# Two graph layers: normalised aggregation, then spectral diffusion over one dense matrix

A Trainium2 kernel in raw Bass, and a series of changes to it. Each change is traced through the code, then its result is given.

The kernel streams a dense 8192 by 8192 matrix as 512 by 512 chunks through eight `raw` slots. "T" items feed the aggregation product, "A" items the spectral product into `part`, and "Z" items the final product. Scalar writes the rounded half `hi`, the vector engine or GpSimd writes the remainder `lo`, and the tensor engine multiplies from four `hi`/`lo` slots. `BODY` is a schedule of 32 items, run 14 times between a head and `LAST_BODY`; in it the vector engine adds each spectral part into `spec` and, together with scalar, normalises a feature block. Ordering between engines comes from counted semaphores, among them `s_hi`, `s_lo` and `s_lo_pool` for the splits, `s_half` for finished halves, `s_added` for `spec` adds, and `s_y` for a new `y_hi`/`y_lo`.

## The inputs

The reference program's inputs, by name, type and shape:

~~~text
x: float32 [8192, 128]
adj: float32 [8192, 8192]
L0_gnn_kernel: float32 [128, 128]
L0_gnn_bias: float32 [128]
L0_gnn_beta: float32 [8192]
L1_gnn_edge_index: int32 [2, 100]
L1_gnn_L: float32 [2, 2]
L1_gnn_mass: float32 [8192]
L1_gnn_evals0: float32 [64]
L1_gnn_evals1: float32 [128]
L1_gnn_diffusion_time: float32 [2, 128]
~~~

## The kernel

This version passes the check below.

~~~python
from contextlib import ExitStack
import concourse.bass as bass
from concourse import mybir
F32 = mybir.dt.float32
F32R = mybir.dt.float32r
ALU = mybir.AluOpType
ACT = mybir.ActivationFunctionType
AX = mybir.AxisListType
P = 128
N = 8192
F = 128
W = 512
TILES = N // P
BLOCKS = N // W
SUB = W // P
CHUNK = SUB * W
HALF = CHUNK // 2
RAW = 8
SPLIT = 4
LEAD = 3
HELD = 2
EPS = 1e-5
LATER = RAW - HELD - LEAD
BODY = [("A", c) for c in range(HELD)]
for i in range(BLOCKS - LEAD - HELD):
    BODY += [("A", HELD + i), ("T", LEAD + i)] if HELD + i < BLOCKS - LATER else [("T", LEAD + i)]
BODY += [("A", c) for c in range(BLOCKS - LEAD, BLOCKS - LATER)]
BODY += [("T", t) for t in range(BLOCKS - HELD, BLOCKS)]
BODY += [("A", BLOCKS - 3), ("T", 0), ("A", BLOCKS - 2), ("A", BLOCKS - 1)] + [("T", t) for t in range(1, LEAD)]
LAST_BODY = [("A", c) for c in range(HELD)]
for i in range(BLOCKS - LEAD - HELD):
    LAST_BODY += [None if i < LEAD else ("A", HELD + i - LEAD), ("T", LEAD + i)]
LAST_BODY += [("T", t) for t in range(BLOCKS - HELD, BLOCKS)]
LAST_BODY += [("A", c) for c in range(BLOCKS - (RAW - HELD), BLOCKS)]
assert BODY.index(("T", BLOCKS - HELD)) == LAST_BODY.index(("T", BLOCKS - HELD)) and len(LAST_BODY) == len(BODY)
L = len(BODY)
assert L == 2 * BLOCKS and BODY.index(("T", BLOCKS - HELD)) + RAW == L and L % RAW == 0
GAP_HEAD = RAW - HELD - LEAD
HEAD = BLOCKS + GAP_HEAD + LEAD
PASSES = BLOCKS - 2
LAST = HEAD + PASSES * L
TAIL = LAST + L
FINAL = TAIL + BLOCKS
ITEMS = [("T", t) for t in range(BLOCKS)] + [None] * GAP_HEAD + [("T", t) for t in range(LEAD)]
ITEMS += BODY * PASSES + LAST_BODY
ITEMS += [("A", c) for c in range(BLOCKS)] + [("Z", g) for g in range(BLOCKS * BLOCKS)]
def is_loaded(n):
    return ITEMS[n] is not None and not (ITEMS[n][0] == "A" and ITEMS[n][1] < HELD)
def is_turned(item):
    return item[0] == "T" and item[1] >= BLOCKS - HELD
LOADS = [sum(is_loaded(n) for n in range(at % RAW, at + 1, RAW)) for at in range(len(ITEMS))]
def running(marks):
    counts, count = [], 0
    for mark in marks:
        count += bool(mark)
        counts.append(count)
    return counts
STEPS = running(item is not None and item[0] == "T" and not is_turned(item) for item in ITEMS)
GPSIMD_LOW = {("A", c) for c in (2, 14, 15)}
BY_GPSIMD = [h == 1 and n < TAIL and ITEMS[n] in GPSIMD_LOW for n in range(len(ITEMS)) for h in range(2)]
LOW_GPSIMD = running(BY_GPSIMD)
LOW_VECTOR = running(ITEMS[u // 2] is not None and not BY_GPSIMD[u] for u in range(len(BY_GPSIMD)))
def missing_after(n):
    count = 0
    while n + 1 + count < len(ITEMS) and ITEMS[n + 1 + count] is None:
        count += 1
    return count
def build(nc, adj_t, adj_n, x_tiles, x_blocks, beta_mass, gnn_kernel, bias, evals0, evals1, times, x1_store, out):
    with ExitStack() as ctx:
        def sb(name, shape, dt=F32):
            return ctx.enter_context(nc.sbuf_tensor(name, shape, dt))
        def pb(name, shape):
            return ctx.enter_context(nc.psum_tensor(name, shape, F32))
        def sem(name):
            return ctx.enter_context(nc.semaphore(name))
        raw = sb("raw", [P, RAW, CHUNK])
        hi = sb("hi", [P, SPLIT, HALF], F32R)
        lo = sb("lo", [P, SPLIT, HALF], F32R)
        w_hi = sb("w_hi", [P, TILES * F], F32R)
        w_lo = sb("w_lo", [P, TILES * F], F32R)
        spec = sb("spec", [P, N])
        y_hi = sb("y_hi", [P, W], F32R)
        y_lo = sb("y_lo", [P, W], F32R)
        xi = sb("xi", [P, W])
        work = sb("work", [P, W])
        rows = sb("rows", [P, 2 * W])
        held_sums = sb("held_sums", [P, SUB, HELD])
        unused = sb("unused", [P, W], mybir.dt.bfloat16)
        k_sb = sb("k_sb", [P, F])
        bias_sb = sb("bias_sb", [P, F])
        ident = sb("ident", [P, P])
        ones = sb("ones", [P, 1])
        t_sb = sb("t_sb", [P, 2])
        bm = sb("bm", [P, 2 * SUB])
        e0 = xi[:, 0:TILES]
        e1 = xi[:, TILES:TILES + P]
        deg = sb("deg", [P, SUB])
        deg_held = sb("deg_held", [P, SUB])
        inv = sb("inv", [P, SUB])
        stats = sb("stats", [P, SUB, 6])
        mean = sb("mean", [P, SUB])
        gap = sb("gap", [P, SUB])
        var = sb("var", [P, SUB])
        root = sb("root", [P, SUB])
        quot = sb("quot", [P, SUB])
        rstd = sb("rstd", [P, SUB])
        shift = sb("shift", [P, SUB])
        res_t = spec[:, 0:2 * W].rearrange("p (b w) -> p b w", b=2)
        x1_in = spec[:, 2 * W:4 * W].rearrange("p (b w) -> p b w", b=2)
        fin = spec[:, 4 * W:6 * W].rearrange("p (b w) -> p b w", b=2)
        acc = pb("acc", [P, W])
        part = pb("part", [P, 2, W])
        turned = pb("turned", [P, 4, W])
        kout = pb("kout", [P, W])
        degp = turned[:, 3, 0:SUB]
        acc_end = [acc, kout]
        s_raw = [sem(f"s_raw{i}") for i in range(RAW)]
        s_hi = sem("s_hi")
        s_lo = sem("s_lo")
        s_lo_pool = sem("s_lo_pool")
        s_half = sem("s_half")
        s_rows = sem("s_rows")
        s_x = [sem(f"s_quarter{i}") for i in range(4)]
        s_whi = sem("s_whi")
        s_wlo = sem("s_wlo")
        s_zero = sem("s_zero")
        s_deg = sem("s_deg")
        s_share = sem("s_share")
        s_held = sem("s_held")
        s_xb = sem("s_xb")
        s_turn = sem("s_turn")
        s_evals = sem("s_evals")
        s_const = sem("s_const")
        s_ones = sem("s_ones")
        s_ident = sem("s_ident")
        s_negt = sem("s_negt")
        s_exp = sem("s_exp")
        s_xi = sem("s_xi")
        s_diag = sem("s_diag")
        s_agg = sem("s_agg")
        s_aggc = sem("s_aggc")
        s_kout = sem("s_kout")
        s_dve = sem("s_dve")
        s_var = sem("s_var")
        s_root = sem("s_root")
        s_y = sem("s_y")
        s_x1 = sem("s_x1")
        s_added = sem("s_added")
        s_norm = sem("s_norm")
        s_xn = sem("s_xn")
        s_yhi = sem("s_yhi")
        s_coef = sem("s_coef")
        s_zt = sem("s_zt")
        s_zhi = sem("s_zhi")
        s_zlo = sem("s_zlo")
        s_res = sem("s_res")
        s_rt = sem("s_rt")
        s_x1in = [sem("s_x1in0"), sem("s_x1in1")]
        s_sum = sem("s_sum")
        s_fin = sem("s_fin")
        s_out = sem("s_out")
        CONSTS = 3
        CHAIN = 11
        CHAIN_END = 8
        FEATURES_AT = BODY.index(("T", 0)) - 1
        CHAIN_AT = L - 4, L - 3, L - 2
        BIAS_AT = FEATURES_AT
        TURN_AT, SUM_AT, ROOT_AT, OUT_AT = 3, 6, 8, 11
        Z_TURN, Z_SPLIT = 11, 14
        out_blocks = out.rearrange("(b k p) f -> b p k f", k=SUB, p=P)
        block = ctx.enter_context(nc.Block())
        def landed(eng, q, m):
            per_pass = 0 if isinstance(m, int) else LOADS[q + L] - LOADS[q]
            eng.wait_ge(s_raw[q % RAW], m * (16 * per_pass) + 16 * LOADS[q])
        def halves(q, m, h):
            return m * (2 * L) + 2 * q + h + 1
        def turns(q, m, h):
            count = sum(item is not None and is_turned(item) for item in ITEMS[:q])
            return m * (2 * HELD) + 2 * count + h + 1
        def wait_low(eng, q, m, h):
            u = 2 * q + h
            done, counts = (s_lo_pool, LOW_GPSIMD) if BY_GPSIMD[u] else (s_lo, LOW_VECTOR)
            per_pass = 0 if isinstance(m, int) else counts[u + 2 * L] - counts[u]
            eng.wait_ge(done, m * per_pass + counts[u])
        def step_for(q, h):
            return 1 + (2 * missing_after(q) if h else 0)
        @block.sync
        def _(sp):
            def load(src, index, q, m):
                in_loop = not isinstance(m, int)
                before = (q + L if in_loop else q) - RAW
                while before >= 0 and ITEMS[before] is None:
                    before -= RAW
                if before >= 0:
                    u = 2 * before + 1
                    if ITEMS[before][0] == "T":
                        done, count, per_pass = s_rows, 2 * STEPS[before], 2 * (BLOCKS - HELD)
                    elif BY_GPSIMD[u]:
                        done, count, per_pass = s_lo_pool, LOW_GPSIMD[u], len(GPSIMD_LOW)
                    elif before < TAIL:
                        done, count, per_pass = s_lo, LOW_VECTOR[u], 2 * L - len(GPSIMD_LOW)
                    else:
                        done, count, per_pass = s_lo, LOW_VECTOR[u], 2 * L
                    sp.wait_ge(done, m * per_pass + count - per_pass if in_loop else count)
                sp.dma_start(raw[:, q % RAW, :], src[bass.ds(index, 1), :, :].rearrange("a p n -> p (a n)"))\
                  .then_inc(s_raw[q % RAW], 16)
            def load_step(t, block_at, q, m):
                if t < BLOCKS - HELD:
                    load(adj_t, block_at + t + HELD, q, m)
                else:
                    load(adj_n, block_at + t + HELD - BLOCKS, q, m)
            for n in range(HEAD):
                if n < 4:
                    quarter = slice(n * N // 4, (n + 1) * N // 4)
                    sp.dma_start(spec[:, quarter], x_tiles[:, quarter]).then_inc(s_x[n], 16)
                if ITEMS[n] is not None:
                    load_step(ITEMS[n][1], BLOCKS * (n >= BLOCKS), n, 0)
            def one_pass(order, q0, m, block_at):
                for q, item in enumerate(order):
                    if item is None:
                        continue
                    kind, t = item
                    if kind == "A":
                        if t >= HELD:
                            load(adj_n, block_at + t, q0 + q, m)
                    else:
                        load_step(t, block_at + (BLOCKS if t >= LEAD else 2 * BLOCKS), q0 + q, m)
            one_pass(BODY, HEAD, 0, 0)
            with sp.Fori(1, PASSES) as m:
                one_pass(BODY, HEAD, m, m * BLOCKS)
            one_pass(LAST_BODY, LAST, 0, PASSES * BLOCKS)
            for c in range(HELD, BLOCKS):
                load(adj_n, (BLOCKS - 1) * BLOCKS + c, TAIL + c, 0)
            def final(q0, m, first):
                for g in range(BLOCKS):
                    load(adj_t, m * (2 * BLOCKS) + first + g, q0 + g, m)
            final(FINAL, 0, 0)
            with sp.Fori(0, (BLOCKS - 2) // 2) as m:
                final(FINAL + BLOCKS, m, BLOCKS)
                final(FINAL + 2 * BLOCKS, m, 2 * BLOCKS)
            final(FINAL + (BLOCKS - 1) * BLOCKS, 0, (BLOCKS - 1) * BLOCKS)
            sp.wait_ge(s_out, 16 * BLOCKS)
            sp.wait_ge(s_x1, 16 * BLOCKS)
        @block.gpsimd
        def _(pool):
            nc.gpsimd.memset(ones[:, :], 1.0).then_inc(s_ones, 1)
            nc.gpsimd.memset(ident[:, :], 0.0).then_inc(s_ident, 1)
            pool.wait_ge(s_ident, 1)
            nc.gpsimd.affine_select(out=ident[:, :], in_=ident[:, :], compare_op=ALU.not_equal, fill=1.0,
                                    base=0, pattern=[[-1, P]], channel_multiplier=1).then_inc(s_ident, 1)
            def add_rows(t, q, m, s):
                landed(pool, q, m)
                before = m * (2 * (BLOCKS - HELD)) + 2 * (STEPS[q] - 1)
                head = isinstance(m, int) and m + s == 0
                first, second = raw[:, q % RAW, 0:HALF], raw[:, q % RAW, HALF:CHUNK]
                if t == 0:
                    if not head:
                        pool.wait_ge(s_deg, m + s)
                    wait_low(pool, q, m, 1)
                    nc.gpsimd.tensor_tensor(rows[:, :], first, second, ALU.add).then_inc(s_rows, 2)
                    return
                pool.wait_ge(s_rows, before)
                nc.gpsimd.tensor_tensor(rows[:, :], rows[:, :], first, ALU.add).then_inc(s_rows, 1)
                pool.wait_ge(s_rows, before + 1)
                wait_low(pool, q, m, 1)
                if head:
                    pool.wait_ge(s_share, t)
                    nc.gpsimd.tensor_tensor(rows[:, 0:W], rows[:, 0:W], second[:, 0:W], ALU.add).then_inc(s_rows, 1)
                else:
                    nc.gpsimd.tensor_tensor(rows[:, :], rows[:, :], second, ALU.add).then_inc(s_rows, 1)
            def low(q, m):
                pool.wait_ge(s_hi, halves(q, m, 1))
                wait_low(pool, q, m, 0)
                u = 2 * q + 1
                nc.gpsimd.tensor_tensor(lo[:, u % SPLIT, :], raw[:, q % RAW, HALF:CHUNK],
                                        hi[:, u % SPLIT, :].bitcast(F32), ALU.subtract).then_inc(s_lo_pool, 1)
            def add_bias(m, s):
                pool.wait_ge(s_agg, m + s + 1)
                nc.gpsimd.tensor_tensor(xi[:, :].rearrange("p (k f) -> p k f", f=F),
                                        xi[:, :].rearrange("p (k f) -> p k f", f=F),
                                        bias_sb[:, :].unsqueeze(1).to_broadcast([P, SUB, F]), ALU.add).then_inc(s_xb, 1)
            pool.wait_ge(s_const, 16 * CONSTS)
            for n in range(HEAD):
                if ITEMS[n] is not None and not is_turned(ITEMS[n]):
                    add_rows(ITEMS[n][1], n, 0, n // BLOCKS)
                if n == BLOCKS:
                    add_bias(0, 0)
            def one_pass(order, q0, m, s):
                for q, item in enumerate(order):
                    if item is not None and item[0] == "T" and not is_turned(item):
                        t = item[1]
                        add_rows(t, q0 + q, m, s + (0 if t >= LEAD else 1))
                    if item in GPSIMD_LOW:
                        low(q0 + q, m)
                    if q == BIAS_AT:
                        add_bias(m, s)
            with pool.Fori(0, PASSES) as m:
                one_pass(BODY, HEAD, m, 1)
            one_pass(LAST_BODY, LAST, 0, BLOCKS - 1)
            pool.wait_ge(s_exp, 2)
            pool.wait_ge(s_y, BLOCKS)
            for c in range(BLOCKS):
                if c:
                    pool.wait_ge(s_coef, 2 * c)
                nc.gpsimd.tensor_tensor(rows[:, 0:W].rearrange("p (k f) -> p k f", f=P),
                                        e1.unsqueeze(1).to_broadcast([P, SUB, P]),
                                        e0[:, c * SUB:(c + 1) * SUB].unsqueeze(2).to_broadcast([P, SUB, P]),
                                        ALU.mult).then_inc(s_coef, 1)
                pool.wait_ge(s_coef, 2 * c + 1)
                pool.wait_ge(s_added, (BLOCKS - 1) * BLOCKS + c + 2)
                nc.gpsimd.tensor_tensor(spec[:, c * W:(c + 1) * W], rows[:, 0:W], spec[:, c * W:(c + 1) * W],
                                        ALU.mult).then_inc(s_coef, 1)
        @block.scalar
        def _(act):
            act.dma_start(k_sb[:, :], gnn_kernel).then_inc(s_const, 16)
            act.dma_start(bias_sb[:, :], bias.partition_broadcast(P)).then_inc(s_const, 16)
            act.dma_start(t_sb[:, :], times).then_inc(s_const, 16)
            def split(q, m, item, between=None):
                turn = is_turned(item)
                if not turn:
                    landed(act, q, m)
                for h in range(2):
                    if not (isinstance(m, int) and 2 * q + h < SPLIT):
                        act.wait_ge(s_half, halves(q, m, h) - SPLIT)
                    if turn:
                        act.wait_ge(s_turn, turns(q, m, h))
                        src = turned[:, 2 * h:2 * h + 2, :].rearrange("p a w -> p (a w)")
                    else:
                        src = raw[:, q % RAW, h * HALF:(h + 1) * HALF]
                    nc.scalar.activation(hi[:, (2 * q + h) % SPLIT, :], src, ACT.Copy).then_inc(s_hi, step_for(q, h))
                    if h == 0 and between is not None:
                        between()
                    if sums:
                        held_row_sum(m, *sums.pop(0))
                if turn:
                    sums.extend((q, item[1] - BLOCKS + HELD, k) for k in range(SUB))
                    held_row_sum(m, *sums.pop(0))
            sums = []
            def held_row_sum(m, q, i, k):
                before = SUB * sum(item is not None and is_turned(item) for item in ITEMS[:q]) + k
                if before > 0:
                    act.wait_ge(s_held, m * (SUB * HELD) + before)
                nc.scalar.activation(unused[:, :], raw[:, q % RAW, k * W:(k + 1) * W], ACT.Copy,
                                     accum_out=held_sums[:, k, i:i + 1]).then_inc(s_held, 1)
            def load_block(m, s):
                if not (isinstance(m, int) and s + m == 0):
                    act.wait_ge(s_y, m + s)
                act.dma_start(xi[:, :], x_blocks[bass.ds(m + s, 1), :, :].rearrange("a p n -> p (a n)"))\
                   .then_inc(s_xi, 16)
                act.dma_start(bm[:, :], beta_mass[bass.ds(m + s, 1), :, :].rearrange("a p n -> p (a n)"))\
                   .then_inc(s_xi, 16)
            def diag(m, s):
                act.wait_ge(s_xi, m * 32 + 32 * (s + 1))
                if not (isinstance(m, int) and s + m == 0):
                    act.wait_ge(s_x1, m * 16 + 16 * s)
                for k in range(SUB):
                    nc.scalar.activation(work[:, k * P:(k + 1) * P], ident[:, :], ACT.Copy,
                                         scale=bm[:, k:k + 1]).then_inc(s_diag, 1)
            def copy_agg(m, s, bank):
                act.wait_ge(s_agg, m + s + 1)
                nc.scalar.activation(work[:, :], bank, ACT.Copy).then_inc(s_aggc, 1)
            def take_root(m, nth):
                act.wait_ge(s_var, m + nth + 1)
                nc.scalar.activation(root[:, :], var[:, :], ACT.Sqrt).then_inc(s_root, 1)
            def normalise(m, s):
                act.wait_ge(s_norm, m + s + 1)
                for k in range(SUB):
                    cols = slice(k * F, (k + 1) * F)
                    nc.scalar.activation(work[:, cols], work[:, cols], ACT.Identity, scale=rstd[:, k:k + 1],
                                         bias=shift[:, k:k + 1]).then_inc(s_xn, 1)
            def mass_high(m, s, last_a):
                act.wait_ge(s_xn, m * SUB + SUB * (s + 1))
                if last_a is not None:
                    act.wait_ge(s_half, last_a)
                for k in range(SUB):
                    cols = slice(k * F, (k + 1) * F)
                    nc.scalar.activation(y_hi[:, cols], work[:, cols], ACT.Copy, scale=bm[:, SUB + k:SUB + k + 1])\
                      .then_inc(s_yhi, 1)
            def store_x1(m, s):
                act.wait_ge(s_y, m + s + 1)
                act.dma_start(x1_store[bass.ds(m + s, 1), :, :].rearrange("a p n -> p (a n)"), work[:, :])\
                   .then_inc(s_x1, 16)
            load_block(0, 0)
            for n in range(HEAD):
                if n < 4:
                    quarter = slice(n * N // 4, (n + 1) * N // 4)
                    act.wait_ge(s_x[n], 16)
                    nc.scalar.activation(w_hi[:, quarter], spec[:, quarter], ACT.Copy).then_inc(s_whi, 1)
                if ITEMS[n] is not None:
                    split(n, 0, ITEMS[n])
                if 7 <= n < 7 + N // HALF:
                    if n == 7:
                        act.wait_ge(s_wlo, 4)
                    here = spec[:, (n - 7) * HALF:(n - 6) * HALF]
                    nc.scalar.activation(here, here, ACT.Copy, scale=0.0)\
                      .then_inc(s_zero if n < 6 + N // HALF else s_added, 1)
                if n == 4:
                    act.wait_ge(s_ident, 2)
                    diag(0, 0)
                if n == HEAD - 2:
                    copy_agg(0, 0, part[:, 0, :])
            while sums:
                held_row_sum(0, *sums.pop(0))
            take_root(0, 0)
            normalise(0, 0)
            mass_high(0, 0, None)
            def one_pass(order, q0, m, s):
                for q, item in enumerate(order):
                    between = None
                    if q == L - 1 and item == BODY[-1]:
                        between = lambda: mass_high(m, s + 1, halves(q0 + BODY.index(("A", BLOCKS - 1)), m, 1))
                    if item is not None:
                        split(q0 + q, m, item, between)
                    if q == 4:
                        store_x1(m, s)
                        load_block(m, s + 1)
                    if q == 10:
                        diag(m, s + 1)
                    if q == FEATURES_AT + 1:
                        copy_agg(m, s + 1, acc[:, :])
                    if q == L - 3:
                        take_root(m, s + 1)
                    if q == L - 2:
                        normalise(m, s + 1)
                if order is LAST_BODY:
                    mass_high(m, s + 1, halves(q0 + L - 1, m, 1))
                assert not sums
            with act.Fori(0, PASSES) as m:
                one_pass(BODY, HEAD, m, 0)
            one_pass(LAST_BODY, LAST, 0, PASSES)
            def split_z(c):
                act.wait_ge(s_zt, c + 1)
                nc.scalar.activation(w_hi[:, c * W:(c + 1) * W], turned[:, c % 4, :], ACT.Copy).then_inc(s_zhi, 1)
            for e in range(2 * BLOCKS):
                split(TAIL + e, 0, ITEMS[TAIL + e])
                if e == 0:
                    store_x1(0, BLOCKS - 1)
                    act.dma_start(e0, evals0.partition_broadcast(P)).then_inc(s_evals, 16)
                    act.dma_start(e1, evals1.partition_broadcast(P)).then_inc(s_evals, 16)
                if e == 1:
                    act.wait_ge(s_negt, 1)
                    act.wait_ge(s_evals, 32)
                    nc.scalar.activation(e0, e0, ACT.Exp, scale=t_sb[:, 0:1]).then_inc(s_exp, 1)
                    nc.scalar.activation(e1, e1, ACT.Exp, scale=t_sb[:, 1:2]).then_inc(s_exp, 1)
                if 0 <= e - Z_SPLIT < BLOCKS:
                    split_z(e - Z_SPLIT)
            def finish(g, m, j, b):
                if g == 0:
                    if j == 0:
                        act.wait_ge(s_zt, BLOCKS)
                        act.wait_ge(s_x1, 16 * BLOCKS)
                    act.dma_start(x1_in[:, b, :], x1_store[bass.ds(m * 2 + j, 1), :, :]
                                  .rearrange("a p n -> p (a n)")).then_inc(s_x1in[b], 16)
                if g == 1:
                    act.wait_ge(s_half, halves(FINAL + (j + 1) * BLOCKS - 1, m, 1))
                    nc.scalar.activation(res_t[:, b, :], acc_end[b][:, :], ACT.Copy).then_inc(s_res, 1)
                if g == ROOT_AT:
                    take_root(m * 2, BLOCKS + j)
                if g == OUT_AT:
                    act.wait_ge(s_fin, m * 2 + j + 1)
                    act.dma_start(out_blocks[bass.ds(m * 2 + j, 1), :, :, :].rearrange("a p k f -> (a p) k f"),
                                  fin[:, b, :].rearrange("p (k f) -> p k f", f=F)).then_inc(s_out, 16)
                if g == BLOCKS - 1:
                    act.wait_ge(s_out, m * 32 + 16 * (j + 1))
            def final(q0, m, j, b):
                for g in range(BLOCKS):
                    split(q0 + g, m, ("Z", g))
                    finish(g, m, j, b)
            with act.Fori(0, (BLOCKS - 2) // 2) as m:
                final(FINAL + BLOCKS, m, 0, 0)
                final(FINAL + 2 * BLOCKS, m, 1, 1)
            final(FINAL + (BLOCKS - 1) * BLOCKS, 0, BLOCKS - 2, 0)
            for g in range(BLOCKS):
                finish(g, 0, BLOCKS - 1, 1)
        @block.vector
        def _(dve):
            chain = [0]
            def link(ins, base):
                chain[0] += 1
                ins.then_inc(s_dve, 1)
                dve.wait_ge(s_dve, base + chain[0])
            def split(q, m, item, between=None):
                for h in range(2):
                    if h == 1 and between is not None:
                        between()
                    if BY_GPSIMD[2 * q + h]:
                        continue
                    dve.wait_ge(s_hi, halves(q, m, h))
                    if is_turned(item):
                        src = turned[:, 2 * h:2 * h + 2, :].rearrange("p a w -> p (a w)")
                    else:
                        src = raw[:, q % RAW, h * HALF:(h + 1) * HALF]
                    nc.vector.tensor_tensor(lo[:, (2 * q + h) % SPLIT, :], src,
                                            hi[:, (2 * q + h) % SPLIT, :].bitcast(F32), ALU.subtract)\
                      .then_inc(s_lo, 1)
            def add_part(m, s, c, q):
                dve.wait_ge(s_half, halves(q, m, 1))
                if True:
                    dve.wait_ge(s_added, m * BLOCKS + s * BLOCKS + c + 1)
                here = spec[:, (c % BLOCKS) * W:(c % BLOCKS + 1) * W]
                nc.vector.tensor_tensor(here, part[:, c % 2, :], here, ALU.add).then_inc(s_added, 1)
            def statistics(src, base):
                for k in range(SUB):
                    ins = nc.vector.bn_stats(stats[:, k, :], src[:, k * F:(k + 1) * F])
                link(ins, base)
                nc.vector.tensor_tensor(mean[:, :], stats[:, :, 1], stats[:, :, 4], ALU.add)
                nc.vector.tensor_tensor(gap[:, :], stats[:, :, 1], stats[:, :, 4], ALU.subtract)
                link(nc.vector.tensor_tensor(var[:, :], stats[:, :, 2], stats[:, :, 5], ALU.add), base)
                nc.vector.tensor_scalar(mean[:, :], mean[:, :], 0.5, None, ALU.mult)
                nc.vector.tensor_scalar(var[:, :], var[:, :], 1.0 / F, EPS, ALU.mult, ALU.add)
                link(nc.vector.scalar_tensor_tensor(out=quot[:, :], in0=gap[:, :], scalar=0.25, in1=gap[:, :],
                                                    op0=ALU.mult, op1=ALU.mult), base)
                nc.vector.tensor_tensor(var[:, :], var[:, :], quot[:, :], ALU.add).then_inc(s_var, 1)
            def reciprocal_root(m, nth, base):
                dve.wait_ge(s_root, m + nth + 1)
                link(nc.vector.reciprocal(rstd[:, :], root[:, :]), base)
                link(nc.vector.scalar_tensor_tensor(out=quot[:, :], in0=var[:, :], scalar=0.5, in1=rstd[:, :],
                                                    op0=ALU.mult, op1=ALU.mult), base)
                link(nc.vector.scalar_tensor_tensor(out=quot[:, :], in0=root[:, :], scalar=0.5, in1=quot[:, :],
                                                    op0=ALU.mult, op1=ALU.add), base)
                link(nc.vector.reciprocal(rstd[:, :], quot[:, :]), base)
            def centre(dst, src, k):
                return nc.vector.tensor_scalar(dst[:, k * F:(k + 1) * F], src[:, k * F:(k + 1) * F],
                                               mean[:, k:k + 1], rstd[:, k:k + 1], ALU.subtract, ALU.mult)
            def layer0(m, s):
                chain[0] = 0
                base = m * CHAIN + s * CHAIN
                dve.wait_ge(s_deg, m + s + 1)
                dve.wait_ge(s_xi, m * 32 + 32 * (s + 1))
                dve.wait_ge(s_held, m * (SUB * HELD) + SUB * HELD * (s + 1))
                nc.vector.tensor_reduce(deg_held[:, :], held_sums[:, :, :], AX.X, ALU.add)
                link(nc.vector.tensor_tensor(deg[:, :], degp, bm[:, 0:SUB], ALU.add), base)
                link(nc.vector.tensor_tensor(deg[:, :], deg[:, :], deg_held[:, :], ALU.add), base)
                link(nc.vector.reciprocal(inv[:, :], deg[:, :]), base)
            def layer0_sum(m, s):
                base = m * CHAIN + s * CHAIN
                dve.wait_ge(s_kout, m + s + 1)
                dve.wait_ge(s_xb, m + s + 1)
                for k in range(SUB):
                    cols = slice(k * F, (k + 1) * F)
                    ins = nc.vector.scalar_tensor_tensor(out=work[:, cols], in0=kout[:, cols], scalar=inv[:, k:k + 1],
                                                         in1=xi[:, cols], op0=ALU.mult, op1=ALU.add)
                link(ins, base)
                statistics(work, base)
            def layer0_normalise(m, s):
                base = m * CHAIN + s * CHAIN
                reciprocal_root(m, s, base)
                nc.vector.scalar_tensor_tensor(out=shift[:, :], in0=mean[:, :], scalar=-1.0, in1=rstd[:, :],
                                               op0=ALU.mult, op1=ALU.mult).then_inc(s_norm, 1)
            def layer0_mass(m, s):
                dve.wait_ge(s_yhi, m * SUB + SUB * (s + 1))
                for k in range(SUB):
                    cols = slice(k * F, (k + 1) * F)
                    ins = nc.vector.scalar_tensor_tensor(out=y_lo[:, cols], in0=work[:, cols],
                                                         scalar=bm[:, SUB + k:SUB + k + 1],
                                                         in1=y_hi[:, cols].bitcast(F32),
                                                         op0=ALU.mult, op1=ALU.subtract)
                ins.then_inc(s_y, 1)
                assert chain[0] == CHAIN
            LAYER0 = [layer0, layer0_sum, layer0_normalise, layer0_mass]
            dve.wait_ge(s_const, 16 * CONSTS)
            nc.vector.tensor_scalar(t_sb[:, :], t_sb[:, :], -1.0, None, ALU.mult).then_inc(s_negt, 1)
            for n in range(HEAD):
                if n < 4:
                    quarter = slice(n * N // 4, (n + 1) * N // 4)
                    dve.wait_ge(s_whi, n + 1)
                    nc.vector.tensor_tensor(w_lo[:, quarter], spec[:, quarter], w_hi[:, quarter].bitcast(F32),
                                            ALU.subtract).then_inc(s_wlo, 1)
                if ITEMS[n] is not None:
                    split(n, 0, ITEMS[n])
                if 1 <= n < BLOCKS - HELD:
                    tile = raw[:, n % RAW, (SUB - 1) * W:SUB * W]
                    if n == 1:
                        nc.vector.tensor_copy(kout[:, :], tile).then_inc(s_share, 1)
                    else:
                        dve.wait_ge(s_share, n - 1)
                        nc.vector.tensor_tensor(kout[:, :], kout[:, :], tile, ALU.add).then_inc(s_share, 1)
                if n == BLOCKS - 1:
                    dve.wait_ge(s_rows, 2 * (BLOCKS - HELD))
                    dve.wait_ge(s_share, BLOCKS - HELD - 1)
                    nc.vector.tensor_tensor(rows[:, W:2 * W], rows[:, W:2 * W], kout[:, :], ALU.add)\
                      .then_inc(s_share, 1)
            for part_of in LAYER0:
                part_of(0, 0)
            dve.wait_ge(s_zero, N // HALF - 1)
            def one_pass(order, q0, m, s):
                for q, item in enumerate(order):
                    if q in CHAIN_AT:
                        LAYER0[CHAIN_AT.index(q)](m, s + 1)
                    between = None
                    if q == L - 1 and item == BODY[-1]:
                        between = lambda: layer0_mass(m, s + 1)
                    if item is not None:
                        split(q0 + q, m, item, between)
                    if q >= 2 and order[q - 2] is not None and order[q - 2][0] == "A":
                        add_part(m, s, order[q - 2][1], q0 + q - 2)
                for q in range(len(order) - 2, len(order)):
                    if order[q][0] == "A":
                        add_part(m, s, order[q][1], q0 + q)
                if order is LAST_BODY:
                    layer0_mass(m, s + 1)
            with dve.Fori(0, PASSES) as m:
                one_pass(BODY, HEAD, m, 0)
            one_pass(LAST_BODY, LAST, 0, PASSES)
            for e in range(2 * BLOCKS):
                split(TAIL + e, 0, ITEMS[TAIL + e])
                if 0 <= e - 2 < BLOCKS:
                    add_part(0, BLOCKS - 1, e - 2, TAIL + e - 2)
                if 0 <= e - Z_SPLIT < BLOCKS:
                    c = e - Z_SPLIT
                    dve.wait_ge(s_zhi, c + 1)
                    nc.vector.tensor_tensor(w_lo[:, c * W:(c + 1) * W], turned[:, c % 4, :],
                                            w_hi[:, c * W:(c + 1) * W].bitcast(F32), ALU.subtract).then_inc(s_zlo, 1)
            def finish(g, m, j, b):
                base = BLOCKS * CHAIN + m * (2 * CHAIN_END) + j * CHAIN_END
                if g == SUM_AT:
                    chain[0] = 0
                    dve.wait_ge(s_rt, m * 2 + j + 1)
                    dve.wait_ge(s_x1in[b], m * 16 + 16 * (j // 2 + 1))
                    link(nc.vector.tensor_tensor(x1_in[:, b, :], turned[:, 2 + b, :], x1_in[:, b, :], ALU.add), base)
                    statistics(x1_in[:, b, :], base)
                if g == ROOT_AT:
                    reciprocal_root(m * 2, BLOCKS + j, base)
                    for k in range(SUB):
                        ins = centre(fin[:, b, :], x1_in[:, b, :], k)
                    ins.then_inc(s_fin, 1)
                    assert chain[0] == CHAIN_END
            def final(q0, m, j, b):
                for g in range(BLOCKS):
                    split(q0 + g, m, ("Z", g))
                    finish(g, m, j, b)
            with dve.Fori(0, (BLOCKS - 2) // 2) as m:
                final(FINAL + BLOCKS, m, 0, 0)
                final(FINAL + 2 * BLOCKS, m, 1, 1)
            final(FINAL + (BLOCKS - 1) * BLOCKS, 0, BLOCKS - 2, 0)
            for g in range(BLOCKS):
                finish(g, 0, BLOCKS - 1, 1)
        @block.tensor
        def _(pe):
            def multiply(dst, left_hi, left_lo, first_tile, q, m, start, stop, ahead=None, between=None):
                for h in range(2):
                    at = (2 * q + h) % SPLIT
                    pe.wait_ge(s_hi, halves(q, m, h))
                    for k in range(2):
                        cols = slice((first_tile + 2 * h + k) * P, (first_tile + 2 * h + k + 1) * P)
                        moving = hi[:, at, k * W:(k + 1) * W]
                        nc.tensor.matmul(dst, left_hi[:, cols], moving, start=(start and h == 0 and k == 0), stop=False)
                        nc.tensor.matmul(dst, left_lo[:, cols], moving, start=False, stop=False)
                    wait_low(pe, q, m, h)
                    for k in range(2):
                        cols = slice((first_tile + 2 * h + k) * P, (first_tile + 2 * h + k + 1) * P)
                        ins = nc.tensor.matmul(dst, left_hi[:, cols], lo[:, at, k * W:(k + 1) * W],
                                               start=False, stop=(stop and h == 1 and k == 1))
                    ins.then_inc(s_half, step_for(q, h))
                    if ahead is not None and is_turned(ahead):
                        turn_half(ahead, q + 2, m, h)
                    if between is not None and h == 0:
                        between()
            def turn_half(item, q, m, h):
                landed(pe, q, m)
                if item[1] > BLOCKS - HELD:
                    wait_low(pe, q - 1, m, h)
                for k in range(2):
                    for b in range(SUB):
                        at = b * W + (2 * h + k) * P
                        turn = nc.tensor.transpose(turned[:, 2 * h + k, b * P:(b + 1) * P],
                                                   raw[:, q % RAW, at:at + P], ident[:, :])
                turn.then_inc(s_turn, 1)
            def first_product(t, q, m, s, bank, ahead=None):
                if t == 0 and not (isinstance(m, int) and m + s < 2):
                    pe.wait_ge(s_aggc, m + s)
                multiply(bank, w_hi, w_lo, SUB * ((t + HELD) % BLOCKS), q, m, t == 0, False, ahead)
                if t == BLOCKS - 1:
                    pe.wait_ge(s_diag, m * SUB + SUB * (s + 1))
                    for k in range(SUB):
                        cols = slice(k * P, (k + 1) * P)
                        ins = nc.tensor.matmul(bank[:, cols], xi[:, cols], work[:, cols],
                                               start=False, stop=(k == SUB - 1))
                    ins.then_inc(s_agg, 1)
                    degree_product(m, s)
            def degree_product(m, s):
                pe.wait_ge(s_rows, m * (2 * (BLOCKS - HELD)) + 2 * (BLOCKS - HELD) * (s + 1))
                if isinstance(m, int) and m + s == 0:
                    pe.wait_ge(s_share, BLOCKS - HELD)
                for k in range(SUB):
                    for a in range(2):
                        ins = nc.tensor.matmul(turned[:, 3, k:k + 1], rows[:, a * W + k * P:a * W + (k + 1) * P],
                                               ones[:, :], start=(a == 0), stop=(a == 1))
                ins.then_inc(s_deg, 1)
            def feature_product(m, s):
                pe.wait_ge(s_aggc, m + s + 1)
                for k in range(SUB):
                    cols = slice(k * P, (k + 1) * P)
                    ins = nc.tensor.matmul(kout[:, k * F:(k + 1) * F], work[:, cols], k_sb[:, :], start=True, stop=True)
                ins.then_inc(s_kout, 1)
            def second_product(c, q, m, s, ahead=None, between=None):
                if c == 0:
                    pe.wait_ge(s_y, m + s + 1)
                if c >= 1:
                    pe.wait_ge(s_added, m * BLOCKS + s * BLOCKS + c)
                multiply(part[:, c % 2, :], y_hi, y_lo, 0, q, m, True, True, ahead, between)
            pe.wait_ge(s_const, 16 * CONSTS)
            pe.wait_ge(s_ones, 1)
            pe.wait_ge(s_ident, 2)
            for n in range(HEAD):
                if ITEMS[n] is None:
                    continue
                t = ITEMS[n][1]
                if n < BLOCKS:
                    pe.wait_ge(s_wlo, max(u + HELD for u in range(n + 1) if u < BLOCKS - HELD) // 4 + 1)
                    first_product(t, n, 0, 0, part[:, 0, :], ITEMS[n + 2] if n + 2 < BLOCKS else None)
                else:
                    first_product(t, n, 0, 1, acc[:, :])
                    if t == 0:
                        feature_product(0, 0)
            def one_pass(order, q0, m, s):
                for q, item in enumerate(order):
                    kind, t = item or (None, None)
                    ahead = order[q + 2] if q + 2 < len(order) else None
                    if item is None:
                        pass
                    elif kind == "A":
                        between = (lambda: feature_product(m, s + 1)) if q == FEATURES_AT else None
                        second_product(t, q0 + q, m, s, ahead, between)
                    elif t >= LEAD:
                        first_product(t, q0 + q, m, s + 1, acc[:, :], ahead)
                    else:
                        first_product(t, q0 + q, m, s + 2, acc[:, :], ahead)
            with pe.Fori(0, PASSES) as m:
                one_pass(BODY, HEAD, m, 0)
            one_pass(LAST_BODY, LAST, 0, PASSES)
            for e in range(2 * BLOCKS):
                if e < BLOCKS:
                    second_product(e, TAIL + e, 0, BLOCKS - 1)
                else:
                    pe.wait_ge(s_zlo, e - BLOCKS + 1)
                    multiply(acc[:, :], w_hi, w_lo, SUB * (e - BLOCKS), TAIL + e, 0,
                             e == BLOCKS, e == 2 * BLOCKS - 1)
                c = e - Z_TURN
                if 0 <= c < BLOCKS:
                    pe.wait_ge(s_coef, 2 * (c + 1))
                    if c >= 4:
                        pe.wait_ge(s_zlo, c - 3)
                    for k in range(SUB):
                        at = c * W + k * P
                        turn = nc.tensor.transpose(turned[:, c % 4, k * P:(k + 1) * P], spec[:, at:at + P], ident[:, :])
                    turn.then_inc(s_zt, 1)
            def finish(g, m, j, b):
                if g == TURN_AT:
                    pe.wait_ge(s_res, m * 2 + j + 1)
                    for k in range(SUB):
                        cols = slice(k * P, (k + 1) * P)
                        turn = nc.tensor.transpose(turned[:, 2 + b, cols], res_t[:, b, cols], ident[:, :])
                    turn.then_inc(s_rt, 1)
            def final(q0, m, j, b):
                for g in range(BLOCKS):
                    multiply(acc_end[1 - b][:, :], w_hi, w_lo, SUB * g, q0 + g, m, g == 0, g == BLOCKS - 1)
                    finish(g, m, j, b)
            with pe.Fori(0, (BLOCKS - 2) // 2) as m:
                final(FINAL + BLOCKS, m, 0, 0)
                final(FINAL + 2 * BLOCKS, m, 1, 1)
            final(FINAL + (BLOCKS - 1) * BLOCKS, 0, BLOCKS - 2, 0)
            finish(TURN_AT, 0, BLOCKS - 1, 1)
def kernel(**inputs):
    import numpy as np
    import concourse.bacc as bacc
    from concourse.bass_utils import run_bass_kernel_spmd
    adj = np.asarray(inputs["adj"])
    x = np.asarray(inputs["x"])
    beta_mass = np.stack([np.asarray(inputs["L0_gnn_beta"]), np.asarray(inputs["L1_gnn_mass"])])
    arrays = {
        "adj_t": adj.reshape(BLOCKS, W, BLOCKS, SUB, P).transpose(0, 2, 4, 3, 1).reshape(-1, P, CHUNK),
        "adj_n": adj.reshape(BLOCKS, SUB, P, BLOCKS, W).transpose(0, 3, 2, 1, 4).reshape(-1, P, CHUNK),
        "x_tiles": x.reshape(TILES, P, F).transpose(1, 0, 2).reshape(P, TILES * F),
        "x_blocks": x.reshape(BLOCKS, SUB, P, F).transpose(0, 2, 1, 3).reshape(BLOCKS, P, SUB * F),
        "beta_mass": beta_mass.reshape(2, BLOCKS, SUB, P).transpose(1, 3, 0, 2).reshape(BLOCKS, P, 2 * SUB),
        "gnn_kernel": np.asarray(inputs["L0_gnn_kernel"]),
        "bias": np.asarray(inputs["L0_gnn_bias"]),
        "evals0": np.asarray(inputs["L1_gnn_evals0"]),
        "evals1": np.asarray(inputs["L1_gnn_evals1"]),
        "times": np.asarray(inputs["L1_gnn_diffusion_time"]).T,
    }
    arrays = {name: np.ascontiguousarray(a) for name, a in arrays.items()}
    nc = bacc.Bacc("TRN2", target_bir_lowering=False, num_devices=1)
    args = [nc.dram_tensor(name, a.shape, F32, kind="ExternalInput").ap() for name, a in arrays.items()]
    args.append(nc.dram_tensor("x1_store", (BLOCKS, P, SUB * F), F32).ap())
    args.append(nc.dram_tensor("out", (N, F), F32, kind="ExternalOutput").ap())
    build(nc, *args)
    result = run_bass_kernel_spmd(nc, [arrays], core_ids=[0])
    return result.results[0]["out"]
~~~

## The check

Each version is built for the chip and then run in the instruction-level simulator with its race detector on. The run must end, and the outputs must be finite and agree with the reference within bounds. A version can fail by a data race (a PSUM bank conflict among them), a semaphore race, a deadlock, NaN or inf, wrong values, a read of memory that it has not written, or a refusal by the build. The simulator fills memory that was never written with NaN and refuses most reads of bytes that still belong to an earlier tile.

## Change 1, to the kernel above

~~~diff
--- before.py
+++ after.py
@@ -26,7 +26,7 @@
     BODY += [("A", HELD + i), ("T", LEAD + i)] if HELD + i < BLOCKS - LATER else [("T", LEAD + i)]
 BODY += [("A", c) for c in range(BLOCKS - LEAD, BLOCKS - LATER)]
 BODY += [("T", t) for t in range(BLOCKS - HELD, BLOCKS)]
-BODY += [("A", BLOCKS - 3), ("T", 0), ("A", BLOCKS - 2), ("A", BLOCKS - 1)] + [("T", t) for t in range(1, LEAD)]
+BODY += [("A", BLOCKS - 3), ("T", 0), ("T", 1), ("A", BLOCKS - 2), ("A", BLOCKS - 1), ("T", 2)]
 LAST_BODY = [("A", c) for c in range(HELD)]
 for i in range(BLOCKS - LEAD - HELD):
     LAST_BODY += [None if i < LEAD else ("A", HELD + i - LEAD), ("T", LEAD + i)]
@@ -56,7 +56,7 @@
         counts.append(count)
     return counts
 STEPS = running(item is not None and item[0] == "T" and not is_turned(item) for item in ITEMS)
-GPSIMD_LOW = {("A", c) for c in (2, 14, 15)}
+GPSIMD_LOW = {("A", c) for c in (1, 15)}
 BY_GPSIMD = [h == 1 and n < TAIL and ITEMS[n] in GPSIMD_LOW for n in range(len(ITEMS)) for h in range(2)]
 LOW_GPSIMD = running(BY_GPSIMD)
 LOW_VECTOR = running(ITEMS[u // 2] is not None and not BY_GPSIMD[u] for u in range(len(BY_GPSIMD)))
@@ -603,9 +603,10 @@
                 one_pass(BODY, HEAD, m, 0)
             one_pass(LAST_BODY, LAST, 0, PASSES)
             for e in range(2 * BLOCKS):
-                split(TAIL + e, 0, ITEMS[TAIL + e])
                 if 0 <= e - 2 < BLOCKS:
-                    add_part(0, BLOCKS - 1, e - 2, TAIL + e - 2)
+                    split(TAIL + e, 0, ITEMS[TAIL + e], lambda: add_part(0, BLOCKS - 1, e - 2, TAIL + e - 2))
+                else:
+                    split(TAIL + e, 0, ITEMS[TAIL + e])
                 if 0 <= e - Z_SPLIT < BLOCKS:
                     c = e - Z_SPLIT
                     dve.wait_ge(s_zhi, c + 1)
~~~

The change moves `("T", 1)` ahead of the last two A items in `BODY`, sets `GPSIMD_LOW` to chunks 1 and 15, and runs the tail's `add_part` between the halves of `split`. Two things are to be checked: whether `add_part` reads `part[:, 0, :]` for chunk 14 before the next pass's chunk 0 overwrites it, and whether each tail `add_part` can complete before its item's second half is split.

The vector engine's `one_pass` adds a chunk's part two places after its item, behind the `split` there, or after the loop for an item in the last two places. The new `BODY` puts chunk 14 at place 29 and `("T", 2)` at place 31. At place 31 the vector engine therefore issues the first `lo` half, `layer0_mass` with `ins.then_inc(s_y, 1)`, the second half, and only then chunk 14's `add_part`, which reads `part[:, 0, :]`.

In the next pass chunk 0 writes `part[:, 0, :]`. For `c == 0`, `second_product` has only `pe.wait_ge(s_y, m + s + 1)`; the `s_added` wait needs `c >= 1`. The tensor engine's newest wait on a vector `lo` covers `("T", 2)`'s second half, also before the add. Scalar's split of chunk 0 waits on `landed` and `s_half`, which do not carry it either.

Each tail `add_part` waits on item `TAIL + e - 2`, whose halves were split two turns earlier, so that place holds. Chunk 14's read and chunk 0's write remain unordered on one PSUM bank across 128 partitions, a data race; the Trainium skill's "PSUM — Partial Sum Buffer" lists this engine pair as colliding.

Verdict: it fails with a data race.

Result: the version failed with a data race.

~~~text
PsumBankConflict: PSUM bank conflict (core 0): PE WRITE(part) and the earlier DVE READ(part) both use PSUM bank 1, partitions 0-31, and nothing orders them: the earlier instruction is DVE instruction #190 and engine PE is only synchronized with DVE instructions through #189. Two engines may not access one 2048-byte PSUM bank within the same 32-partition quadrant at the same time, reads included and whether or not their bytes overlap (here partitions 0-127 on DVE and 0-127 on PE): the bank is one single-ported RAM per partition and the hardware does not arbitrate. On trn2 the NEFF runs to completion and NRT reports TRAINIUM_NC_ERROR_TYPE_PSUM_COLLISION (NRT_EXEC_COMPLETED_WITH_ERR, code 1004), a colliding read can return corrupted data and a colliding Activation or DVE write is mostly dropped; measured for every pairing of a PE write, an Activation read or write and a DVE read or write in one block, clean across quadrants and across banks. Order the two with a semaphore wait, or put them on different banks. (neuron-cc's scheduler fences such pairs, in a pass concourse does not run; Tile serializes the accesses to each PSUM bank.)
[cut]
~~~

## Change 2, to the kernel above

~~~diff
--- before.py
+++ after.py
@@ -56,7 +56,7 @@
         counts.append(count)
     return counts
 STEPS = running(item is not None and item[0] == "T" and not is_turned(item) for item in ITEMS)
-GPSIMD_LOW = {("A", c) for c in (2, 14, 15)}
+GPSIMD_LOW = {("A", c) for c in (1, 14, 15)}
 BY_GPSIMD = [h == 1 and n < TAIL and ITEMS[n] in GPSIMD_LOW for n in range(len(ITEMS)) for h in range(2)]
 LOW_GPSIMD = running(BY_GPSIMD)
 LOW_VECTOR = running(ITEMS[u // 2] is not None and not BY_GPSIMD[u] for u in range(len(BY_GPSIMD)))
@@ -590,10 +590,14 @@
                     between = None
                     if q == L - 1 and item == BODY[-1]:
                         between = lambda: layer0_mass(m, s + 1)
+                    last = order[q - 2] if q >= 2 else None
+                    add = last is not None and last[0] == "A"
+                    if add and item is not None and item[0] == "A":
+                        between = lambda: add_part(m, s, last[1], q0 + q - 2)
                     if item is not None:
                         split(q0 + q, m, item, between)
-                    if q >= 2 and order[q - 2] is not None and order[q - 2][0] == "A":
-                        add_part(m, s, order[q - 2][1], q0 + q - 2)
+                    if add and not (item is not None and item[0] == "A"):
+                        add_part(m, s, last[1], q0 + q - 2)
                 for q in range(len(order) - 2, len(order)):
                     if order[q][0] == "A":
                         add_part(m, s, order[q][1], q0 + q)
@@ -603,9 +607,10 @@
                 one_pass(BODY, HEAD, m, 0)
             one_pass(LAST_BODY, LAST, 0, PASSES)
             for e in range(2 * BLOCKS):
-                split(TAIL + e, 0, ITEMS[TAIL + e])
                 if 0 <= e - 2 < BLOCKS:
-                    add_part(0, BLOCKS - 1, e - 2, TAIL + e - 2)
+                    split(TAIL + e, 0, ITEMS[TAIL + e], lambda: add_part(0, BLOCKS - 1, e - 2, TAIL + e - 2))
+                else:
+                    split(TAIL + e, 0, ITEMS[TAIL + e])
                 if 0 <= e - Z_SPLIT < BLOCKS:
                     c = e - Z_SPLIT
                     dve.wait_ge(s_zhi, c + 1)
~~~

The change gives GpSimd the second-half `lo` of chunk 1 instead of chunk 2, and calls `add_part` between the halves of `split` when both items are A, and in the tail. Two things are to be checked: whether the tensor engine can reach the awaited `s_half` without the half still unsplit, and whether the `raw` slot of chunk 1 is reloaded only after GpSimd's `low` has read it.

Inside the split of A item `q`, `add_part` waits for `halves(q - 2, 1)`. The vector engine finished its `lo` of item `q - 2` two splits before, and GpSimd's `low` waits only for `s_hi` and its item's first half, behind GpSimd's work for earlier items. The product's `s_added` wait reaches back to chunk `c - 2`, already added. The tensor engine looks ahead to a later `lo` once: the `turn_half` inside place 23 waits for place 24's `lo`. In `BODY` the nested adds await even places 0 to 20, or place 26 from place 28, after 24 is split; in `LAST_BODY` they await even places 8 to 20, or places 26 to 29 from places 28 to 31. Inside place 26, `feature_product` waits for scalar's `copy_agg` at place 27, which needs no `lo` later than place 25's. In the tail, item `e - 2` follows a turn of chunk `e - 14`, also added. No wait needs the unsplit half.

Chunk 1 is at item 23, slot 7, filled as `("T", 15)` at item 15. The next load of slot 7 is `("T", 6)`, `BODY` place 9. `load` finds `BY_GPSIMD[u]` true and waits for `s_lo_pool` at 3m + 1, which is chunk 1's `low` in pass m; in `LAST_BODY` it waits for 43. `low` itself waits for `s_hi` and `wait_low(pool, q, m, 0)`, so scalar's and the vector engine's reads are covered too.

Verdict: it passes the check.

Result: the version passed the check.

## Change 3, to the kernel above

~~~diff
--- before.py
+++ after.py
@@ -26,7 +26,7 @@
     BODY += [("A", HELD + i), ("T", LEAD + i)] if HELD + i < BLOCKS - LATER else [("T", LEAD + i)]
 BODY += [("A", c) for c in range(BLOCKS - LEAD, BLOCKS - LATER)]
 BODY += [("T", t) for t in range(BLOCKS - HELD, BLOCKS)]
-BODY += [("A", BLOCKS - 3), ("T", 0), ("A", BLOCKS - 2), ("A", BLOCKS - 1)] + [("T", t) for t in range(1, LEAD)]
+BODY += [("A", BLOCKS - 3), ("T", 0), ("T", 1), ("A", BLOCKS - 2), ("A", BLOCKS - 1), ("T", 2)]
 LAST_BODY = [("A", c) for c in range(HELD)]
 for i in range(BLOCKS - LEAD - HELD):
     LAST_BODY += [None if i < LEAD else ("A", HELD + i - LEAD), ("T", LEAD + i)]
~~~

The change moves `("T", 1)` ahead of the last two A items in `BODY`, so that these each come one place later. Two things are to be checked: whether `mass_high` and `layer0_mass` can still complete inside the split of `("T", 2)` with chunk 15 just before it, and whether chunk 14's `add_part` is ordered before the next pass's chunk 0 writes `part[:, 0, :]`.

Chunk 15 moves to `BODY` place 30 and `("T", 2)` stays at 31. After the first half of that split, scalar's `mass_high` waits on `s_half` for chunk 15's second half. That product needs scalar's `hi` at place 30, the vector engine's first-half `lo` at place 30, GpSimd's `low`, and chunk 13's add, which the vector engine issues at place 28. None lies behind `("T", 2)`'s second half, so `mass_high` signals `s_yhi` and `layer0_mass` completes.

Chunk 14 is now at place 29, so the vector engine calls its `add_part` at place 31, after the whole `split`. `layer0_mass`, between the halves, has by then issued `ins.then_inc(s_y, 1)`. The next pass's chunk 0 writes `part[:, 0, :]`, the bank chunk 14's add reads, since 14 % 2 is 0. Its guard is `pe.wait_ge(s_y, m + s + 1)`; only `c >= 1` waits on `s_added`. The earlier wait for `("T", 2)`'s second `lo` also ends before the add.

A tensor write and a vector read thus meet unordered in one bank, a collision by the Trainium skill's "PSUM — Partial Sum Buffer".

Verdict: it fails with a data race.

Result: the version failed with a data race.

~~~text
PsumBankConflict: PSUM bank conflict (core 0): PE WRITE(part) and the earlier DVE READ(part) both use PSUM bank 1, partitions 0-31, and nothing orders them: the earlier instruction is DVE instruction #189 and engine PE is only synchronized with DVE instructions through #188. Two engines may not access one 2048-byte PSUM bank within the same 32-partition quadrant at the same time, reads included and whether or not their bytes overlap (here partitions 0-127 on DVE and 0-127 on PE): the bank is one single-ported RAM per partition and the hardware does not arbitrate. On trn2 the NEFF runs to completion and NRT reports TRAINIUM_NC_ERROR_TYPE_PSUM_COLLISION (NRT_EXEC_COMPLETED_WITH_ERR, code 1004), a colliding read can return corrupted data and a colliding Activation or DVE write is mostly dropped; measured for every pairing of a PE write, an Activation read or write and a DVE read or write in one block, clean across quadrants and across banks. Order the two with a semaphore wait, or put them on different banks. (neuron-cc's scheduler fences such pairs, in a pass concourse does not run; Tile serializes the accesses to each PSUM bank.)
[cut]
~~~

## Change 4, to the kernel above

~~~diff
--- before.py
+++ after.py
@@ -56,7 +56,7 @@
         counts.append(count)
     return counts
 STEPS = running(item is not None and item[0] == "T" and not is_turned(item) for item in ITEMS)
-GPSIMD_LOW = {("A", c) for c in (2, 14, 15)}
+GPSIMD_LOW = {("A", c) for c in (1, 15)}
 BY_GPSIMD = [h == 1 and n < TAIL and ITEMS[n] in GPSIMD_LOW for n in range(len(ITEMS)) for h in range(2)]
 LOW_GPSIMD = running(BY_GPSIMD)
 LOW_VECTOR = running(ITEMS[u // 2] is not None and not BY_GPSIMD[u] for u in range(len(BY_GPSIMD)))
~~~

The change sets `GPSIMD_LOW` to chunks 1 and 15, so GpSimd takes the second-half `lo` of chunk 1, and the vector engine takes those of chunks 2 and 14. Two things are to be checked: whether `low` on chunk 1's held `raw` slot is ordered after its load and before its reuse, and whether every wait on `s_lo` and `s_lo_pool` matches the new per-pass counts.

Chunk 1 is not loaded itself: `is_loaded` is false for it, and its slot was filled by `("T", 15)` eight items before. Scalar's `split` of chunk 1 calls `landed`, whose count includes that load, and `low` waits for scalar's second-half `s_hi`. `low` also waits for `wait_low(pool, q, m, 0)`, the vector engine's first-half read. Reuse comes with `("T", 6)` at `BODY` place 9: `load` finds chunk 1 in `BY_GPSIMD` and waits for `s_lo_pool` at 2m + 1, the increment of chunk 1's `low` in pass m. Load, reads and reload are ordered.

Each `BODY` pass now gives 62 `s_lo` and 2 `s_lo_pool`. `load` uses `2 * L - len(GPSIMD_LOW)` = 62 and `len(GPSIMD_LOW)` = 2; `wait_low` takes the same differences from `LOW_VECTOR` and `LOW_GPSIMD`. Chunks 2 and 14 fail `BY_GPSIMD`, so vector `split` writes both halves and their slots' reloads wait on `s_lo`. In `LAST_BODY`, chunks 1 and 15 raise `s_lo_pool` to 29 and 30; loads at `LAST` + 9 and `TAIL` + 7 wait for these values. Every target is reached.

Verdict: it passes the check.

Result: the version passed the check.
